# A change to a kernel

A Trainium2 kernel in raw Bass. Each change is traced through the code before it is run; then its result is given, and at the end why.

## The inputs

From the reference program:

~~~python
kernel_name = 'mk_adj_preln_d2_adj_r2_4b2689'
~~~

The reference program's inputs, by name, type and shape:

~~~text
x: float32 [4096, 128]
adj: float32 [4096, 4096]
L0_gnn_kernel: float32 [128, 128]
L0_gnn_bias: float32 [128]
L0_gnn_beta: float32 [4096]
L1_gnn_W_msg: float32 [128, 128]
L1_gnn_b_msg: float32 [128]
L1_gnn_W_q: float32 [128, 128]
L1_gnn_W_k: float32 [128, 128]
L1_gnn_gate_bias: float32 []
L1_gnn_W_upd: float32 [256, 128]
L1_gnn_b_upd: float32 [128]
L1_gnn_ln_gamma: float32 [128]
L1_gnn_ln_beta: float32 [128]
~~~

## The kernel

This version passes the check below.

~~~python
import concourse.bass as bass
from concourse import mybir
from contextlib import ExitStack
P = 128
N = 4096
F = 128
CHUNKS = N // P
BLOCKS = 4
W = N // BLOCKS
HALF = 512
SUBS = HALF // P
PAIRS = CHUNKS // 2
RING = 4
SIG_RING = 2
HI_RING = 4
LO_RING = 2
LAG = 3
GROUP = 8
LO_BY_POOL = [1, 3, 4, 6, 7]
LO_BY_DVE = []
SPLIT_IN_GROUP = sorted(LO_BY_POOL + LO_BY_DVE)
HI_BY_DVE = [1, 4, 6]
NATIVE_IN_GROUP = [k for k in range(GROUP) if k not in SPLIT_IN_GROUP]
NS, NN = len(SPLIT_IN_GROUP), len(NATIVE_IN_GROUP)
SPLIT0 = [c for c in range(CHUNKS) if c % GROUP in SPLIT_IN_GROUP]
NATIVE0 = [c for c in range(CHUNKS) if c % GROUP in NATIVE_IN_GROUP]
NSPLIT = len(SPLIT0)
POOL0 = [c for c in SPLIT0 if c % GROUP in LO_BY_POOL]
DVE0 = [c for c in SPLIT0 if c % GROUP in LO_BY_DVE]
DVE1 = [c for c in range(CHUNKS) if c % GROUP in HI_BY_DVE]
ACT1 = [c for c in range(CHUNKS) if c not in DVE1]
LN_EPS = 1e-5
F32 = mybir.dt.float32
F32R = mybir.dt.float32r
ALU = mybir.AluOpType
ACT = mybir.ActivationFunctionType
class Slots:
    def __init__(self, start, project, residual, shift, relu, turn, turned, message, msg_copy, msg_lo,
                 msg_turn, m_hi, m_lo):
        self.start, self.project, self.residual, self.shift, self.relu = start, project, residual, shift, relu
        self.turn, self.turned, self.message, self.msg_copy, self.msg_lo = turn, turned, message, msg_copy, msg_lo
        self.msg_turn, self.m_hi, self.m_lo = msg_turn, m_hi, m_lo
IN_LAYER0 = Slots([1, 15], project=0, residual=3, shift=5, relu=5, turn=4, turned=7, message=6, msg_copy=9,
                  msg_lo=10, msg_turn=8, m_hi=11, m_lo=12)
IN_LAYER1 = Slots([1, 12], project=0, residual=1, shift=2, relu=3, turn=4, turned=5, message=6, msg_copy=7,
                  msg_lo=8, msg_turn=8, m_hi=9, m_lo=10)
FIN_START = [3, 13]
FIN_START_LAST = [0, 1]
(SL_UPDATE, SL_SUM, SL_FRELU, SL_FSTATS, SL_FSHIFT, SL_FNORM) = 1, 2, 3, 4, 6, 7
SL_Q, SL_Q_HI, SL_Q_LO = 24, 25, 26
def gnn_kernel(nc, x, adj_t, weights, rows, cols, out):
    ctx = ExitStack()
    with ctx:
        def sb(name, shape, dt=F32):
            return ctx.enter_context(nc.sbuf_tensor(name, shape, dt))
        def pb(name, shape):
            return ctx.enter_context(nc.psum_tensor(name, shape, F32))
        def sem(name):
            return ctx.enter_context(nc.semaphore(name))
        adj = sb("adj", [P, RING, 2, W])
        sig = sb("sig", [P, SIG_RING, W])
        tile_hi = sb("tile_hi", [P, HI_RING, W], F32R)
        tile_lo = sb("tile_lo", [P, LO_RING, W], F32R)
        h_f32 = sb("h_f32", [P, len(NATIVE0), F])
        HQ = max(2 * W, NSPLIT * F)
        hq_hi = sb("hq_hi", [P, HQ], F32R)
        hq_lo = sb("hq_lo", [P, HQ], F32R)
        x1 = sb("x1", [P, CHUNKS, F])
        u1 = sb("u1", [P, CHUNKS, F])
        msg_hi = sb("msg_hi", [P, CHUNKS, F], F32R)
        msg_lo = sb("msg_lo", [P, CHUNKS, F], F32R)
        msgt_hi = sb("msgt_hi", [P, N], F32R)
        msgt_lo = sb("msgt_lo", [P, N], F32R)
        deg_block = sig[:, 1, :]
        agg_sb = sb("agg_sb", [P, W])
        node_a = sb("node_a", [P, SUBS, F])
        node_b = sb("node_b", [P, HALF])
        msgt_f = sb("msgt_f", [P, HALF])
        node_c = sb("node_c", [P, HALF])
        fin_rows = [node_a[:, :, :], msgt_f[:, :].rearrange("p (a f) -> p a f", a=SUBS)]
        fin_out = [node_b[:, :], node_c[:, :]]
        w_sb = sb("w_sb", [P, 6, F])
        W0, WMSG, WU_H, WU_A, WQ_T, WK_T = (w_sb[:, k, :] for k in range(6))
        rows_sb = sb("rows_sb", [P, 4 * F + 1])
        BIAS0, B_UPD, GAMMA, BETA_LN = (rows_sb[:, k * F:(k + 1) * F] for k in range(4))
        GATE_BIAS = rows_sb[:, 4 * F:4 * F + 1]
        cols_sb = sb("cols_sb", [P, CHUNKS + 1])
        B_MSG = cols_sb[:, CHUNKS:CHUNKS + 1]
        g_hi = sb("g_hi", [P, F], F32R)
        g_lo = sb("g_lo", [P, F], F32R)
        ident = sb("ident", [P, P])
        ones = sb("ones", [P, 1])
        minus_half = sb("minus_half", [P, GROUP])
        eps = sb("eps", [P, GROUP])
        stats_sb = sb("stats_sb", [P, 2 * SUBS, 6])
        mean_var_sb = sb("mean_var_sb", [P, 2 * SUBS, 2])
        ve_sb = sb("ve_sb", [P, 3, 2 * SUBS])
        def ln_half(hb):
            rows_h = slice(hb * SUBS, (hb + 1) * SUBS)
            return (stats_sb[:, rows_h, :], mean_var_sb[:, rows_h, :], ve_sb[:, 0, rows_h], ve_sb[:, 1, rows_h],
                    ve_sb[:, 2, rows_h])
        def ln_group(g):
            room = agg_sb[:, 11 * GROUP * g:11 * GROUP * (g + 1)]
            return (room[:, 0:6 * GROUP].rearrange("p (k s) -> p k s", s=6),
                    room[:, 6 * GROUP:8 * GROUP].rearrange("p (k s) -> p k s", s=2),
                    room[:, 8 * GROUP:9 * GROUP], room[:, 9 * GROUP:10 * GROUP], room[:, 10 * GROUP:11 * GROUP])
        inv_deg = sb("inv_deg", [P, W // P])
        agg_ps = pb("agg_ps", [P, W])
        logit_ps = pb("logit_ps", [P, 2, W])
        deg_sum = logit_ps[:, :, :]
        scr = pb("scr", [P, W])
        SCR0, SCR1 = scr[:, 0:HALF], scr[:, HALF:W]
        x_landed = [sem(f"x_landed{g}") for g in range(CHUNKS // GROUP)]
        w_landed = sem("w_landed")
        rows_landed = sem("rows_landed")
        cols_landed = sem("cols_landed")
        adj_landed = [sem(f"adj_landed{r}") for r in range(RING)]
        consts_ready = sem("consts_ready")
        ident_zeroed = sem("ident_zeroed")
        ident_ready = sem("ident_ready")
        bn_done = sem("bn_done")
        stats_ready = sem("stats_ready")
        eps_added = sem("eps_added")
        rstd_ready = sem("rstd_ready")
        shift_ready = sem("shift_ready")
        h_ready = sem("h_ready")
        h_hi_ready = sem("h_hi_ready")
        h_lo_ready = sem("h_lo_ready")
        bias_added = sem("bias_added")
        g_ready = sem("g_ready")
        g_hi_ready = sem("g_hi_ready")
        g_lo_ready = sem("g_lo_ready")
        diagonal_set = sem("diagonal_set")
        deg_added = sem("deg_added")
        deg_done = sem("deg_done")
        adj_hi_ready = sem("adj_hi_ready")
        adj_lo_pool = sem("adj_lo_pool")
        adj_lo_dve = sem("adj_lo_dve")
        adj_used = sem("adj_used")
        sum_copied = sem("sum_copied")
        projected = sem("projected")
        inv_ready = sem("inv_ready")
        x1_ready = sem("x1_ready")
        h2_ready = sem("h2_ready")
        h2_turned = sem("h2_turned")
        h2t_ready = sem("h2t_ready")
        msgt_ready = sem("msgt_ready")
        msgt_copied = sem("msgt_copied")
        u1_ready = sem("u1_ready")
        msgt_split = sem("msgt_split")
        msg_turned = sem("msg_turned")
        msg_hi_ready = sem("msg_hi_ready")
        msg_split = sem("msg_split")
        q_ready = sem("q_ready")
        q_hi_ready = sem("q_hi_ready")
        q_lo_ready = sem("q_lo_ready")
        logit_ready = sem("logit_ready")
        sig_ready = sem("sig_ready")
        squared = sem("squared")
        gate_ready = sem("gate_ready")
        gate_hi_act = sem("gate_hi_act")
        gate_hi_dve = sem("gate_hi_dve")
        gate_lo_ready = sem("gate_lo_ready")
        gate_used = sem("gate_used")
        updated = sem("updated")
        summed = sem("summed")
        frelu_ready = sem("frelu_ready")
        norm_ready = sem("norm_ready")
        scaled = sem("scaled")
        out_stored = sem("out_stored")
        N_GROUPS = CHUNKS // GROUP
        HALVES = 2 * BLOCKS
        def sub(ap, e):
            return ap[:, e * P:(e + 1) * P]
        def half(ap, k):
            return ap[:, k * HALF:(k + 1) * HALF]
        def h_split(c, part):
            return part[:, SPLIT0.index(c) * F:(SPLIT0.index(c) + 1) * F]
        def half_nodes(ap, b, hb):
            return ap[:, bass.ds(b * (W // P) + hb * SUBS, SUBS), :]
        def half_cols(ap, b, hb):
            return ap[:, bass.ds(b * W + hb * HALF, HALF)]
        def pair_of(c):
            return (c // 2) % RING
        def landed(eng, layer, b, c):
            eng.wait_ge(adj_landed[pair_of(c)],
                        (b + layer * BLOCKS) * (16 * PAIRS // RING) + 16 * (c // 2 // RING + 1))
        def diagonal_ready(eng, b, c):
            landed(eng, 0, b, c)
            eng.wait_ge(diagonal_set, b * PAIRS + c // 2 + 1)
        def place_free(eng, b, s, ring, first):
            if s >= ring:
                eng.wait_ge(adj_used, b * CHUNKS + SPLIT0[s - ring] + 1)
            elif not first:
                eng.wait_ge(adj_used, (b - 1) * CHUNKS + SPLIT0[s - ring] + 1)
        def wait_adj_lo(eng, b, c):
            if c in POOL0:
                eng.wait_ge(adj_lo_pool, b * len(POOL0) + POOL0.index(c) + 1)
            else:
                eng.wait_ge(adj_lo_dve, b * len(DVE0) + DVE0.index(c) + 1)
        def wait_gate_hi(eng, b, c):
            if c in ACT1:
                eng.wait_ge(gate_hi_act, b * len(ACT1) + ACT1.index(c) + 1)
            else:
                eng.wait_ge(gate_hi_dve, b * len(DVE1) + DVE1.index(c) + 1)
        def prev(b, c, back, first):
            if first and c < back:
                return None
            return b * CHUNKS + (c - back + 1)
        block = ctx.enter_context(nc.Block())
        @block.sync
        def _(sp):
            def load(layer, b, p, first=False):
                done = b * CHUNKS + 2 * (p - RING) + 2
                if first and p < RING and layer == 1:
                    done += BLOCKS * CHUNKS
                if layer == 0 and not first:
                    done = sp.snap(done)
                if layer == 0 and (p >= RING or not first) or layer == 1 and first and p < RING:
                    sp.wait_ge(adj_used, done)
                    sp.wait_ge(deg_added, done)
                elif layer == 1:
                    sp.wait_ge(gate_lo_ready, done)
                src = adj_t[bass.ds(b, 1), p].rearrange("o p g i -> (o p) g i")
                sp.dma_start(adj[:, p % RING, :, :], src).then_inc(adj_landed[p % RING], 16)
            for p in range(PAIRS):
                for g in (2 * p, 2 * p + 1) if 2 * p < N_GROUPS else ():
                    sp.dma_start(x1[:, g * GROUP:(g + 1) * GROUP, :], x[g]).then_inc(x_landed[g], 16)
                load(0, 0, p, first=True)
            with sp.Fori(1, BLOCKS) as b:
                for p in range(PAIRS):
                    load(0, b, p)
            for p in range(PAIRS):
                load(1, 0, p, first=True)
            def store(b, hb):
                sp.wait_ge(scaled, 3 * (2 * b + hb + 1))
                dst = out[bass.ds(2 * b + hb, 1)].rearrange("o p n -> (o p) n")
                sp.dma_start(dst, fin_out[hb]).then_inc(out_stored, 16)
            with sp.Fori(1, BLOCKS) as b:
                for p in range(PAIRS):
                    load(1, b, p)
                    for hb in range(2):
                        if p == (FIN_START[hb] + SL_FNORM + 3) // 2 + RING:
                            store(b - 1, hb)
            for hb in range(2):
                store(BLOCKS - 1, hb)
            sp.wait_ge(out_stored, 16 * HALVES)
        @block.tensor
        def _(pe):
            def split_products(dst, w_hi, w_lo, m_hi, m_lo, start, stop, before_lo=None):
                for k, (wt, mv) in enumerate([(w_hi, m_hi), (w_lo, m_hi), (w_hi, m_lo)]):
                    if k == 2 and before_lo is not None:
                        before_lo()
                    for hf in range(2):
                        mm = pe.matmul(half(dst, hf), wt, mv(hf), start=start and k == 0, stop=stop and k == 2)
                return mm
            pe.wait_ge(w_landed, 16)
            pe.matmul(SCR0[:, 0:F], WQ_T, WK_T, start=True, stop=True).then_inc(g_ready, 1)
            def tile0(b, c, first):
                if first and c % GROUP == 0:
                    pe.wait_ge(h_ready, c // GROUP + 1)
                    pe.wait_ge(h_lo_ready, c // GROUP + 1)
                start, stop = c == 0, c == CHUNKS - 1
                if c in NATIVE0:
                    diagonal_ready(pe, b, c)
                    for hf in range(2):
                        if start and not first:
                            pe.wait_ge(sum_copied, 2 * (b - 1) + hf + 1)
                        mm = pe.matmul(half(agg_ps, hf), h_f32[:, NATIVE0.index(c), :],
                                       half(adj[:, pair_of(c), c % 2, :], hf), start=start, stop=stop)
                else:
                    s = SPLIT0.index(c)
                    if start and not first:
                        pe.wait_ge(sum_copied, 2 * b)
                    pe.wait_ge(adj_hi_ready, b * NSPLIT + s + 1)
                    mm = split_products(agg_ps, h_split(c, hq_hi), h_split(c, hq_lo),
                                        lambda hf: half(tile_hi[:, s % HI_RING, :], hf),
                                        lambda hf: half(tile_lo[:, s % LO_RING, :], hf), start, stop,
                                        lambda: wait_adj_lo(pe, b, c))
                mm.then_inc(adj_used, 1)
            def epilogue0(b, slot, sl):
                for hb in range(2):
                    at, r = slot - sl.start[hb], 2 * b + hb
                    if at == sl.project:
                        pe.wait_ge(sum_copied, 2 * b + 2)
                        if hb == 0:
                            pe.wait_ge(deg_done, b + 1)
                        if not (isinstance(b, int) and b == 0 and hb == 0):
                            pe.wait_ge(msg_split, r)
                            pe.wait_ge(msgt_copied, 2 * r)
                        else:
                            pe.wait_ge(g_lo_ready, 1)
                        if hb == 0:
                            for e in range(W // P):
                                pe.matmul(SCR1[:, e:e + 1], sub(deg_block, e), ones[:, 0:1], start=True, stop=True)
                        for e in range(SUBS):
                            mm = pe.matmul(sub(SCR0, e), sub(agg_sb, hb * SUBS + e), W0, start=True, stop=True)
                        mm.then_inc(projected, 1)
                    if at == sl.turn:
                        pe.wait_ge(h2_ready, r + 1)
                        for e in range(SUBS):
                            mm = pe.transpose(sub(SCR0, e), node_a[:, e, :], ident[:, :])
                        mm.then_inc(h2_turned, 1)
                    if at == sl.message:
                        pe.wait_ge(h2t_ready, r + 1)
                        pe.matmul(SCR1, WMSG, node_b[:, :], start=True, stop=True).then_inc(msgt_ready, 1)
                        for e in range(SUBS):
                            mm = pe.matmul(sub(SCR0, e), sub(node_b, e), WU_H, start=True, stop=True)
                        mm.then_inc(msgt_ready, 1)
                    if at == sl.msg_turn:
                        pe.wait_ge(u1_ready, r + 1)
                        pe.wait_ge(msgt_copied, 2 * (r + 1))
                        for e in range(SUBS):
                            mm = pe.transpose(sub(SCR0, e), sub(msgt_f, e), ident[:, :])
                        mm.then_inc(msg_turned, 1)
            def query(b_next):
                for k, (wt, mv) in enumerate([(g_hi, msgt_hi), (g_lo, msgt_hi), (g_hi, msgt_lo)]):
                    for hf in range(2):
                        mm = pe.matmul(half(scr, hf), wt[:, :], half_cols(mv, b_next, hf), start=k == 0, stop=k == 2)
                mm.then_inc(q_ready, 1)
            def logits(b, c, first):
                if c == 0:
                    pe.wait_ge(q_lo_ready, b + 1)
                if first and c in (0, 24, 28):
                    pe.wait_ge(msgt_split, HALVES if c == 28 else HALVES - 1 if c == 24 else HALVES - 2)
                free = prev(b, c, 2, first)
                if free is not None:
                    pe.wait_ge(sig_ready, free)
                par = b % 2
                split_products(logit_ps[:, c % 2, :], sub(msgt_hi, c), sub(msgt_lo, c),
                               lambda hf: half_cols(hq_hi, par, hf),
                               lambda hf: half_cols(hq_lo, par, hf), True, True).then_inc(logit_ready, 1)
            def aggregate(b, c, first):
                t = b * CHUNKS + c
                if c == 0:
                    pe.wait_ge(sum_copied, 2 * (BLOCKS + b))
                if first and c in (0, 24, 28):
                    pe.wait_ge(msg_split, HALVES if c == 28 else HALVES - 1 if c == 24 else HALVES - 2)
                wait_gate_hi(pe, b, c)
                split_products(agg_ps, msg_hi[:, c, :], msg_lo[:, c, :],
                               lambda hf: half(tile_hi[:, c % HI_RING, :], hf),
                               lambda hf: half(tile_lo[:, c % LO_RING, :], hf), c == 0, c == CHUNKS - 1,
                               lambda: pe.wait_ge(gate_lo_ready, t + 1)).then_inc(gate_used, 1)
            def epilogue1(b, slot, start=FIN_START):
                for hb in range(2):
                    at, r = slot - start[hb], 2 * b + hb
                    if at == SL_UPDATE:
                        pe.wait_ge(sum_copied, 2 * (BLOCKS + b + 1))
                        pe.wait_ge(q_lo_ready, b + 2)
                        for e in range(SUBS):
                            mm = pe.matmul(sub(half(scr, hb), e), sub(agg_sb, hb * SUBS + e), WU_A, start=True, stop=True)
                        mm.then_inc(updated, 1)
            for c in range(CHUNKS):
                tile0(0, c, True)
            pe.wait_ge(ident_ready, 1)
            with pe.Fori(1, BLOCKS) as b:
                for c in range(CHUNKS):
                    tile0(b, c, False)
                    epilogue0(b - 1, c, IN_LAYER0)
            pe.wait_ge(msg_split, HALVES - 2)
            query(0)
            for c in range(CHUNKS):
                logits(0, c, True)
                if c >= LAG:
                    aggregate(0, c - LAG, True)
                epilogue0(BLOCKS - 1, c, IN_LAYER1)
                if c == SL_Q:
                    pe.wait_ge(msg_split, HALVES)
                    query(1)
            with pe.Fori(1, BLOCKS) as b:
                for c in range(CHUNKS):
                    logits(b, c, False)
                    if c >= LAG:
                        aggregate(b, c - LAG, False)
                    else:
                        aggregate(b - 1, CHUNKS - LAG + c, False)
                    epilogue1(b - 1, c)
                    if c == SL_Q:
                        pe.wait_ge(summed, 2 * b)
                        query((b + 1) % BLOCKS)
            for c in range(CHUNKS - LAG, CHUNKS):
                aggregate(BLOCKS - 1, c, False)
            for slot in range(SL_FNORM + 2):
                epilogue1(BLOCKS - 1, slot, FIN_START_LAST)
        @block.scalar
        def _(act):
            act.dma_start(rows_sb[:, :], rows.partition_broadcast(P)).then_inc(rows_landed, 16)
            act.dma_start(cols_sb[:, :], cols).then_inc(cols_landed, 16)
            act.dma_start(w_sb[:, :, :], weights).then_inc(w_landed, 16)
            def h_group(g):
                _, _, _, rstd, shift = ln_group(g)
                act.wait_ge(shift_ready, g + 1)
                for k in range(GROUP):
                    c = g * GROUP + k
                    dst = (h_f32[:, NATIVE0.index(c), :] if c in NATIVE0
                           else u1[:, g * NS + SPLIT_IN_GROUP.index(k), :])
                    i = act.activation(dst, x1[:, c, :], ACT.Relu, bias=shift[:, k:k + 1], scale=rstd[:, k:k + 1])
                i.then_inc(h_ready, 1)
                act.wait_ge(h_ready, g + 1)
                act.activation(hq_hi[:, g * NS * F:(g + 1) * NS * F],
                               u1[:, g * NS:(g + 1) * NS, :].rearrange("p a f -> p (a f)"),
                               ACT.Copy).then_inc(h_hi_ready, 1)
            def adj_hi(b, c, first):
                s = SPLIT0.index(c)
                diagonal_ready(act, b, c)
                place_free(act, b, s, HI_RING, first)
                act.activation(tile_hi[:, s % HI_RING, :], adj[:, pair_of(c), c % 2, :],
                               ACT.Copy).then_inc(adj_hi_ready, 1)
            def copy_sums(done, count, halves=(0, 1)):
                act.wait_ge(done, count)
                for hf in halves:
                    act.activation(half(agg_sb, hf), half(agg_ps, hf), ACT.Copy).then_inc(sum_copied, 1)
            def epilogue0(b, slot, sl):
                for hb in range(2):
                    at, r = slot - sl.start[hb], 2 * b + hb
                    if at == sl.relu:
                        act.wait_ge(shift_ready, N_GROUPS + r + 1)
                        _, _, _, rstd, shift = ln_half(hb)
                        for e in range(SUBS):
                            i = act.activation(node_a[:, e, :], x1[:, bass.ds(b * (W // P) + hb * SUBS + e, 1), :],
                                               ACT.Relu, bias=shift[:, e:e + 1], scale=rstd[:, e:e + 1])
                        i.then_inc(h2_ready, 1)
                    if at == sl.turned:
                        act.wait_ge(h2_turned, r + 1)
                        act.activation(node_b[:, :], SCR0, ACT.Copy).then_inc(h2t_ready, 1)
                    if at == sl.msg_copy:
                        act.wait_ge(msgt_ready, 2 * r + 1)
                        act.activation(msgt_f[:, :], SCR1, ACT.Identity, bias=B_MSG).then_inc(msgt_copied, 1)
                        act.activation(half_cols(msgt_hi, b, hb), SCR1, ACT.Identity,
                                       bias=B_MSG).then_inc(msgt_copied, 1)
                    if at == sl.m_hi:
                        act.wait_ge(msg_turned, r + 1)
                        act.activation(half_nodes(msg_hi, b, hb),
                                       SCR0.rearrange("p (a f) -> p a f", a=SUBS), ACT.Copy).then_inc(msg_hi_ready, 1)
            def q_hi(b_next):
                act.wait_ge(q_ready, b_next + 1)
                act.activation(hq_hi[:, bass.ds((b_next % 2) * W, W)], scr[:, :], ACT.Copy).then_inc(q_hi_ready, 1)
            def square(b, c):
                landed(act, 1, b, c)
                pair = adj[:, pair_of(c), :, :]
                act.activation(pair, pair, ACT.Square).then_inc(squared, 1)
            def sigmoid(b, c, first):
                act.wait_ge(logit_ready, b * CHUNKS + c + 1)
                free = prev(b, c, SIG_RING, first)
                if free is not None:
                    act.wait_ge(gate_ready, free)
                if first and c == 1:
                    act.wait_ge(projected, HALVES - 1)
                act.activation(sig[:, c % SIG_RING, :], logit_ps[:, c % 2, :], ACT.Sigmoid,
                               bias=GATE_BIAS, scale=float(F) ** -0.5).then_inc(sig_ready, 1)
            def gate_hi(b, c, first=False):
                act.wait_ge(gate_ready, b * CHUNKS + c + 1)
                free = prev(b, c, HI_RING, first)
                if free is not None:
                    act.wait_ge(gate_used, free)
                act.activation(tile_hi[:, c % HI_RING, :], adj[:, pair_of(c), c % 2, :],
                               ACT.Copy).then_inc(gate_hi_act, 1)
            def epilogue1(b, slot, start=FIN_START):
                for hb in range(2):
                    at, r = slot - start[hb], 2 * b + hb
                    if at == SL_FRELU:
                        act.wait_ge(summed, r + 1)
                        act.activation(fin_rows[hb], fin_rows[hb], ACT.Relu).then_inc(frelu_ready, 1)
                    if at == SL_FNORM:
                        act.wait_ge(shift_ready, N_GROUPS + HALVES + r + 1)
                        _, _, _, rstd, shift = ln_half(hb)
                        for e in range(SUBS):
                            i = act.activation(sub(fin_out[hb], e), fin_rows[hb][:, e, :], ACT.Identity,
                                               bias=shift[:, e:e + 1], scale=rstd[:, e:e + 1])
                        i.then_inc(norm_ready, 1)
            h_group(0)
            for c in range(CHUNKS):
                if c in (2, 8, 16):
                    h_group(c // 8 + 1)
                if c == 5:
                    act.wait_ge(g_ready, 1)
                    act.activation(g_hi[:, :], SCR0[:, 0:F], ACT.Copy).then_inc(g_hi_ready, 1)
                if c in SPLIT0:
                    adj_hi(0, c, True)
            with act.Fori(1, BLOCKS) as b:
                for c in range(CHUNKS):
                    if c in SPLIT0:
                        adj_hi(b, c, False)
                    if c == 0:
                        copy_sums(adj_used, b * CHUNKS)
                    epilogue0(b - 1, c, IN_LAYER0)
            copy_sums(adj_used, BLOCKS * CHUNKS)
            act.wait_ge(rows_landed, 16)
            q_hi(0)
            square(0, 0)
            for c in range(CHUNKS):
                sigmoid(0, c, True)
                if c - 1 in ACT1:
                    gate_hi(0, c - 1, True)
                if c % 2 == 0 and c + 2 < CHUNKS:
                    square(0, c + 2)
                epilogue0(BLOCKS - 1, c, IN_LAYER1)
                if c == SL_Q_HI:
                    q_hi(1)
            with act.Fori(1, BLOCKS) as b:
                for c in range(CHUNKS):
                    if c == 0:
                        square(b, 0)
                    sigmoid(b, c, False)
                    if c - 1 in ACT1:
                        gate_hi(b, c - 1)
                    if c == 0 and CHUNKS - 1 in ACT1:
                        gate_hi(b - 1, CHUNKS - 1)
                    if c == LAG - 1:
                        copy_sums(gate_used, b * CHUNKS)
                    if c % 2 == 0 and c + 2 < CHUNKS:
                        square(b, c + 2)
                    epilogue1(b - 1, c)
                    if c == SL_Q_HI:
                        q_hi(b + 1)
                    if c == CHUNKS - 2:
                        act.wait_ge(out_stored, 32 * b)
            if CHUNKS - 1 in ACT1:
                gate_hi(BLOCKS - 1, CHUNKS - 1)
            copy_sums(gate_used, BLOCKS * CHUNKS)
            for slot in range(SL_FNORM + 2):
                epilogue1(BLOCKS - 1, slot, FIN_START_LAST)
        @block.vector
        def _(dve):
            dve.memset(ones[:, :], 1.0).then_inc(consts_ready, 1)
            dve.memset(minus_half[:, :], -0.5).then_inc(consts_ready, 1)
            dve.memset(eps[:, :], LN_EPS).then_inc(consts_ready, 1)
            def partial_stats(parts, ln):
                for k, part in enumerate(parts):
                    i = dve.bn_stats(ln[0][:, k, :], part)
                i.then_inc(bn_done, 1)
            def whole_stats(rows_n, ln):
                for k in range(rows_n):
                    i = dve.bn_aggr(ln[1][:, k, :], ln[0][:, k, :])
                i.then_inc(stats_ready, 1)
            def layer_stats(parts, n, ln):
                partial_stats(parts, ln)
                dve.wait_ge(bn_done, n + 1)
                whole_stats(len(parts), ln)
            def layer_shift(n, ln):
                dve.wait_ge(rstd_ready, n + 1)
                dve.scalar_tensor_tensor(out=ln[4], in0=ln[1][:, :, 0], scalar=-1.0,
                                         in1=ln[3], op0=ALU.mult, op1=ALU.mult).then_inc(shift_ready, 1)
            def x_stats(g):
                dve.wait_ge(x_landed[g], 16)
                layer_stats([x1[:, g * GROUP + k, :] for k in range(GROUP)], g, ln_group(g))
            def h_lo(g):
                dve.wait_ge(h_hi_ready, g + 1)
                cols_g = slice(g * NS * F, (g + 1) * NS * F)
                dve.tensor_tensor(hq_lo[:, cols_g], u1[:, g * NS:(g + 1) * NS, :].rearrange("p a f -> p (a f)"),
                                  hq_hi[:, cols_g].bitcast(F32), ALU.subtract).then_inc(h_lo_ready, 1)
            def set_diagonal(b, p):
                landed(dve, 0, b, 2 * p)
                if p // (W // P // 2) != b:
                    dve.sem_inc(diagonal_set, 1)
                    return
                for c in (2 * p, 2 * p + 1):
                    at = sub(adj[:, pair_of(c), c % 2, :], c % (W // P))
                    i = dve.scalar_tensor_tensor(out=at, in0=ident[:, :], scalar=cols_sb[:, c:c + 1], in1=at,
                                                 op0=ALU.mult, op1=ALU.add)
                i.then_inc(diagonal_set, 1)
                dve.wait_ge(diagonal_set, b * PAIRS + p + 1)
            def add_degrees(b, p):
                here = adj[:, p % RING, :, :]
                if p == 1:
                    if b:
                        dve.wait_ge(deg_done, b)
                    dve.tensor_tensor(deg_sum, adj[:, 0, :, :], here, ALU.add).then_inc(deg_added, 4)
                elif 1 < p < PAIRS - 1:
                    dve.wait_ge(deg_added, b * CHUNKS + 2 * p)
                    dve.tensor_tensor(deg_sum, deg_sum, here, ALU.add).then_inc(deg_added, 2)
                elif p == PAIRS - 1:
                    if b > 0:
                        dve.wait_ge(projected, 2 * b - 1)
                    dve.wait_ge(deg_added, (b + 1) * CHUNKS - 2)
                    dve.tensor_tensor(deg_block, deg_sum[:, 0, :], here[:, 0, :], ALU.add).then_inc(deg_added, 1)
                    dve.wait_ge(deg_added, (b + 1) * CHUNKS - 1)
                    dve.tensor_tensor(deg_block, deg_block, here[:, 1, :], ALU.add).then_inc(deg_added, 1)
                    dve.wait_ge(deg_added, (b + 1) * CHUNKS)
                    dve.tensor_tensor(deg_block, deg_sum[:, 1, :], deg_block, ALU.add).then_inc(deg_done, 1)
            def adj_lo(b, c):
                s = SPLIT0.index(c)
                dve.wait_ge(adj_hi_ready, b * NSPLIT + s + 1)
                place_free(dve, b, s, LO_RING, b == 0)
                dve.tensor_tensor(tile_lo[:, s % LO_RING, :], adj[:, pair_of(c), c % 2, :],
                                  tile_hi[:, s % HI_RING, :].bitcast(F32), ALU.subtract).then_inc(adj_lo_dve, 1)
            def epilogue0(b, slot, sl):
                for hb in range(2):
                    at, r = slot - sl.start[hb], 2 * b + hb
                    if at == sl.residual:
                        dve.wait_ge(projected, r + 1)
                        if hb == 0:
                            dve.reciprocal(inv_deg[:, :], SCR1[:, 0:W // P]).then_inc(inv_ready, 1)
                            dve.wait_ge(inv_ready, b + 1)
                            if b == 0:
                                dve.wait_ge(bias_added, N_GROUPS)
                        for e in range(SUBS):
                            c = b * (W // P) + hb * SUBS + e
                            i = dve.scalar_tensor_tensor(
                                out=x1[:, c, :], in0=sub(SCR0, e), scalar=inv_deg[:, hb * SUBS + e:hb * SUBS + e + 1],
                                in1=x1[:, c, :], op0=ALU.mult, op1=ALU.add)
                        i.then_inc(x1_ready, 1)
                        dve.wait_ge(x1_ready, r + 1)
                        layer_stats([x1[:, b * (W // P) + hb * SUBS + e, :] for e in range(SUBS)], N_GROUPS + r,
                                    ln_half(hb))
                    if at == sl.shift:
                        layer_shift(N_GROUPS + r, ln_half(hb))
                    if at == sl.msg_copy:
                        dve.wait_ge(msgt_ready, 2 * r + 2)
                        dve.tensor_tensor(half_nodes(u1, b, hb), SCR0.rearrange("p (a f) -> p a f", a=SUBS),
                                          B_UPD.unsqueeze(1).broadcast_to([P, SUBS, F]), ALU.add).then_inc(u1_ready, 1)
                    if at == sl.msg_lo:
                        dve.wait_ge(msgt_copied, 2 * (r + 1))
                        dve.tensor_tensor(half_cols(msgt_lo, b, hb), msgt_f[:, :],
                                          half_cols(msgt_hi, b, hb).bitcast(F32), ALU.subtract).then_inc(msgt_split, 1)
                    if at == sl.m_lo:
                        dve.wait_ge(msg_hi_ready, r + 1)
                        dve.tensor_tensor(half_nodes(msg_lo, b, hb), SCR0.rearrange("p (a f) -> p a f", a=SUBS),
                                          half_nodes(msg_hi, b, hb).bitcast(F32), ALU.subtract).then_inc(msg_split, 1)
            def q_lo(b_next):
                dve.wait_ge(q_hi_ready, b_next + 1)
                at = bass.ds((b_next % 2) * W, W)
                dve.tensor_tensor(hq_lo[:, at], scr[:, :], hq_hi[:, at].bitcast(F32),
                                  ALU.subtract).then_inc(q_lo_ready, 1)
            def gates(b, c):
                t = b * CHUNKS + c
                dve.wait_ge(squared, b * PAIRS + c // 2 + 1)
                dve.wait_ge(sig_ready, t + 1)
                g = adj[:, pair_of(c), c % 2, :]
                dve.tensor_tensor(g, g, sig[:, c % SIG_RING, :], ALU.mult).then_inc(gate_ready, 1)
            def stats_wait(b, slot):
                for hb in range(2):
                    if slot == FIN_START[hb] + SL_FSTATS + 1:
                        dve.wait_ge(bn_done, N_GROUPS + HALVES + 2 * b + hb + 1)
            def gate_hi(b, c, first=False):
                dve.wait_ge(gate_ready, b * CHUNKS + c + 1)
                free = prev(b, c, HI_RING, first)
                if free is not None:
                    dve.wait_ge(gate_used, free)
                dve.tensor_copy(tile_hi[:, c % HI_RING, :], adj[:, pair_of(c), c % 2, :]).then_inc(gate_hi_dve, 1)
            def gate_lo(b, c, first=False):
                wait_gate_hi(dve, b, c)
                free = prev(b, c, LO_RING, first)
                if free is not None:
                    dve.wait_ge(gate_used, free)
                dve.tensor_tensor(tile_lo[:, c % LO_RING, :], adj[:, pair_of(c), c % 2, :],
                                  tile_hi[:, c % HI_RING, :].bitcast(F32), ALU.subtract).then_inc(gate_lo_ready, 1)
            def epilogue1(b, slot, start=FIN_START):
                for hb in range(2):
                    at, r = slot - start[hb], 2 * b + hb
                    if at == SL_SUM:
                        dve.wait_ge(updated, r + 1)
                        dve.tensor_tensor(fin_rows[hb], half(scr, hb).rearrange("p (a f) -> p a f", a=SUBS),
                                          half_nodes(u1, b, hb), ALU.add).then_inc(summed, 1)
                    if at == SL_FSTATS:
                        dve.wait_ge(frelu_ready, r + 1)
                        partial_stats([fin_rows[hb][:, e, :] for e in range(SUBS)], ln_half(hb))
                        if isinstance(b, int):
                            dve.wait_ge(bn_done, N_GROUPS + HALVES + r + 1)
                            whole_stats(SUBS, ln_half(hb))
                    if at == SL_FSTATS + 1 and not isinstance(b, int):
                        whole_stats(SUBS, ln_half(hb))
                    if at == SL_FSHIFT:
                        layer_shift(N_GROUPS + HALVES + r, ln_half(hb))
            x_stats(0)
            x_stats(1)
            layer_shift(0, ln_group(0))
            dve.wait_ge(cols_landed, 16)
            dve.wait_ge(ident_ready, 1)
            x_stats(2)
            layer_shift(1, ln_group(1))
            set_diagonal(0, 0)
            x_stats(3)
            layer_shift(2, ln_group(2))
            h_lo(0)
            for b in range(BLOCKS):
                for c in range(CHUNKS):
                    if c % 2 == 0:
                        if b or c:
                            set_diagonal(b, c // 2)
                        add_degrees(b, c // 2)
                    if b == 0 and c == 2:
                        layer_shift(3, ln_group(3))
                    if b == 0 and c in (5, 11, 17):
                        h_lo(c // 6 + 1)
                    if b == 0 and c == 6:
                        dve.wait_ge(g_hi_ready, 1)
                        dve.tensor_tensor(g_lo[:, :], SCR0[:, 0:F], g_hi[:, :].bitcast(F32),
                                          ALU.subtract).then_inc(g_lo_ready, 1)
                    if c - 1 in DVE0:
                        adj_lo(b, c - 1)
                    if b:
                        epilogue0(b - 1, c, IN_LAYER0)
            q_lo(0)
            for c in range(CHUNKS):
                gates(0, c)
                if c >= 1:
                    gate_lo(0, c - 1, True)
                if c in DVE1:
                    gate_hi(0, c, True)
                epilogue0(BLOCKS - 1, c, IN_LAYER1)
                if c == SL_Q_LO:
                    q_lo(1)
            with dve.Fori(1, BLOCKS) as b:
                for c in range(CHUNKS):
                    stats_wait(b - 1, c)
                    gates(b, c)
                    if c >= 1:
                        gate_lo(b, c - 1)
                    else:
                        gate_lo(b - 1, CHUNKS - 1)
                    if c in DVE1:
                        gate_hi(b, c)
                    epilogue1(b - 1, c)
                    if c == SL_Q_LO:
                        q_lo(b + 1)
            gate_lo(BLOCKS - 1, CHUNKS - 1)
            for slot in range(SL_FNORM + 2):
                epilogue1(BLOCKS - 1, slot, FIN_START_LAST)
        @block.gpsimd
        def _(pool):
            pool.memset(ident[:, :], 0.0).then_inc(ident_zeroed, 1)
            pool.wait_ge(ident_zeroed, 1)
            pool.affine_select(out=ident[:, :], in_=ident[:, :], compare_op=ALU.not_equal, fill=1.0, base=0,
                               pattern=[[-1, P]], channel_multiplier=1).then_inc(ident_ready, 1)
            pool.wait_ge(consts_ready, 3)
            def inv_std(n, ln):
                rows_n = ln[2].shape[1]
                pool.wait_ge(stats_ready, n + 1)
                pool.tensor_tensor(ln[2], ln[1][:, :, 1], eps[:, 0:rows_n], ALU.add).then_inc(eps_added, 1)
                pool.wait_ge(eps_added, n + 1)
                pool.tensor_tensor(ln[3], ln[2], minus_half[:, 0:rows_n], ALU.pow).then_inc(rstd_ready, 1)
            def adj_lo(b, c, first):
                s = SPLIT0.index(c)
                pool.wait_ge(adj_hi_ready, b * NSPLIT + s + 1)
                place_free(pool, b, s, LO_RING, first)
                pool.tensor_tensor(tile_lo[:, s % LO_RING, :], adj[:, pair_of(c), c % 2, :],
                                   tile_hi[:, s % HI_RING, :].bitcast(F32), ALU.subtract).then_inc(adj_lo_pool, 1)
            for g in range(N_GROUPS):
                inv_std(g, ln_group(g))
            for c in range(CHUNKS):
                if c in POOL0:
                    adj_lo(0, c, True)
                if c % GROUP == GROUP - 1:
                    g = c // GROUP
                    pool.wait_ge(rows_landed, 16)
                    pool.wait_ge(h_ready, g + 1)
                    here = x1[:, g * GROUP:(g + 1) * GROUP, :]
                    pool.tensor_tensor(here, here, BIAS0.unsqueeze(1).broadcast_to([P, GROUP, F]),
                                       ALU.add).then_inc(bias_added, 1)
            with pool.Fori(1, BLOCKS) as b:
                for c in range(CHUNKS):
                    if c in POOL0:
                        adj_lo(b, c, False)
                    for hb in range(2):
                        if c == IN_LAYER0.start[hb] + IN_LAYER0.residual:
                            inv_std(N_GROUPS + 2 * (b - 1) + hb, ln_half(hb))
            for hb in range(2):
                inv_std(N_GROUPS + 2 * (BLOCKS - 1) + hb, ln_half(hb))
            def output_step(step, y, other, r):
                pool.tensor_tensor(y, y, other, [ALU.mult, ALU.add, ALU.add][step]).then_inc(scaled, 1)
                if step < 2:
                    pool.wait_ge(scaled, 3 * r + step + 1)
            with pool.Fori(0, BLOCKS) as b:
                for hb in range(2):
                    r = 2 * b + hb
                    inv_std(N_GROUPS + HALVES + r, ln_half(hb))
                    y = fin_out[hb].rearrange("p (a f) -> p a f", a=SUBS)
                    pool.wait_ge(norm_ready, r + 1)
                    output_step(0, y, GAMMA.unsqueeze(1).broadcast_to([P, SUBS, F]), r)
                    output_step(1, y, BETA_LN.unsqueeze(1).broadcast_to([P, SUBS, F]), r)
                    output_step(2, y, half_nodes(x1, b, hb), r)
def kernel(x, adj, L0_gnn_kernel, L0_gnn_bias, L0_gnn_beta, L1_gnn_W_msg, L1_gnn_b_msg, L1_gnn_W_q, L1_gnn_W_k,
           L1_gnn_gate_bias, L1_gnn_W_upd, L1_gnn_b_upd, L1_gnn_ln_gamma, L1_gnn_ln_beta):
    import numpy as _np
    import concourse.bacc as _bacc
    from concourse import mybir as _mybir
    from concourse.bass_utils import run_bass_kernel_spmd as _run
    a = _np.asarray
    groups = CHUNKS // GROUP
    arrays = {
        "in_x": a(x).reshape(groups, GROUP, P, F).transpose(0, 2, 1, 3),
        "in_adj_t": a(adj).reshape(BLOCKS, W, PAIRS, 2, P).transpose(0, 2, 4, 3, 1),
        "in_weights": _np.stack([a(L0_gnn_kernel), a(L1_gnn_W_msg), a(L1_gnn_W_upd)[:F], a(L1_gnn_W_upd)[F:],
                                 a(L1_gnn_W_q).T, a(L1_gnn_W_k).T], axis=1),
        "in_rows": _np.concatenate([a(L0_gnn_bias), a(L1_gnn_b_upd), a(L1_gnn_ln_gamma), a(L1_gnn_ln_beta),
                                    a(L1_gnn_gate_bias).reshape(1)]),
        "in_cols": _np.concatenate([a(L0_gnn_beta).reshape(CHUNKS, P).T, a(L1_gnn_b_msg).reshape(P, 1)], axis=1),
    }
    arrays = {k: _np.ascontiguousarray(v) for k, v in arrays.items()}
    nc = _bacc.Bacc("TRN2", target_bir_lowering=False, num_devices=1)
    args = [nc.dram_tensor(k, v.shape, _mybir.dt.from_np(v.dtype), kind="ExternalInput").ap()
            for k, v in arrays.items()]
    out = nc.dram_tensor("out_0", (2 * BLOCKS, P, HALF), _mybir.dt.float32, kind="ExternalOutput").ap()
    gnn_kernel(nc, *args, out)
    got = _run(nc, [arrays], core_ids=[0]).results[0]["out_0"]
    return got.reshape(2 * BLOCKS, P, SUBS, F).transpose(0, 2, 1, 3).reshape(N, F)
~~~

## The check

Each version is built for the chip and then run in the instruction-level simulator with its race detector on. The run must end, and the outputs must be finite and agree with the reference within bounds. A version can fail by a data race, a semaphore race, a deadlock, NaN or inf, wrong values, a read of memory that it has not written, or a refusal by the build. The simulator fills memory that was never written with NaN and refuses most reads of bytes that still belong to an earlier tile.

## Change 1, to the kernel above

~~~diff
--- before.py
+++ after.py
@@ -42,8 +42,8 @@
         self.msg_turn, self.m_hi, self.m_lo = msg_turn, m_hi, m_lo
 IN_LAYER0 = Slots([1, 15], project=0, residual=3, shift=5, relu=5, turn=4, turned=7, message=6, msg_copy=9,
                   msg_lo=10, msg_turn=8, m_hi=11, m_lo=12)
-IN_LAYER1 = Slots([1, 12], project=0, residual=1, shift=2, relu=3, turn=4, turned=5, message=6, msg_copy=7,
-                  msg_lo=8, msg_turn=8, m_hi=9, m_lo=10)
+IN_LAYER1 = Slots([1, 12], project=0, residual=1, shift=2, relu=2, turn=4, turned=4, message=6, msg_copy=6,
+                  msg_lo=7, msg_turn=8, m_hi=8, m_lo=9)
 FIN_START = [3, 13]
 FIN_START_LAST = [0, 1]
 (SL_UPDATE, SL_SUM, SL_FRELU, SL_FSTATS, SL_FSHIFT, SL_FNORM) = 1, 2, 3, 4, 6, 7
@@ -166,7 +166,9 @@
         summed = sem("summed")
         frelu_ready = sem("frelu_ready")
         norm_ready = sem("norm_ready")
+        residual_ready = sem("residual_ready")
         scaled = sem("scaled")
+        out_ready = sem("out_ready")
         out_stored = sem("out_stored")
         N_GROUPS = CHUNKS // GROUP
         HALVES = 2 * BLOCKS
@@ -223,9 +225,9 @@
                     sp.wait_ge(gate_lo_ready, done)
                 src = adj_t[bass.ds(b, 1), p].rearrange("o p g i -> (o p) g i")
                 sp.dma_start(adj[:, p % RING, :, :], src).then_inc(adj_landed[p % RING], 16)
+            for g in range(N_GROUPS):
+                sp.dma_start(x1[:, g * GROUP:(g + 1) * GROUP, :], x[g]).then_inc(x_landed[g], 16)
             for p in range(PAIRS):
-                for g in (2 * p, 2 * p + 1) if 2 * p < N_GROUPS else ():
-                    sp.dma_start(x1[:, g * GROUP:(g + 1) * GROUP, :], x[g]).then_inc(x_landed[g], 16)
                 load(0, 0, p, first=True)
             with sp.Fori(1, BLOCKS) as b:
                 for p in range(PAIRS):
@@ -233,14 +235,14 @@
             for p in range(PAIRS):
                 load(1, 0, p, first=True)
             def store(b, hb):
-                sp.wait_ge(scaled, 3 * (2 * b + hb + 1))
+                sp.wait_ge(out_ready, 2 * b + hb + 1)
                 dst = out[bass.ds(2 * b + hb, 1)].rearrange("o p n -> (o p) n")
                 sp.dma_start(dst, fin_out[hb]).then_inc(out_stored, 16)
             with sp.Fori(1, BLOCKS) as b:
                 for p in range(PAIRS):
                     load(1, b, p)
                     for hb in range(2):
-                        if p == (FIN_START[hb] + SL_FNORM + 3) // 2 + RING:
+                        if p == (FIN_START[hb] + SL_FNORM + 2) // 2 + RING:
                             store(b - 1, hb)
             for hb in range(2):
                 store(BLOCKS - 1, hb)
@@ -259,6 +261,7 @@
             def tile0(b, c, first):
                 if first and c % GROUP == 0:
                     pe.wait_ge(h_ready, c // GROUP + 1)
+                if first and c % GROUP == SPLIT_IN_GROUP[0]:
                     pe.wait_ge(h_lo_ready, c // GROUP + 1)
                 start, stop = c == 0, c == CHUNKS - 1
                 if c in NATIVE0:
@@ -320,7 +323,7 @@
                 mm.then_inc(q_ready, 1)
             def logits(b, c, first):
                 if c == 0:
-                    pe.wait_ge(q_lo_ready, b + 1)
+                    pe.wait_ge(q_hi_ready, b + 1)
                 if first and c in (0, 24, 28):
                     pe.wait_ge(msgt_split, HALVES if c == 28 else HALVES - 1 if c == 24 else HALVES - 2)
                 free = prev(b, c, 2, first)
@@ -329,7 +332,8 @@
                 par = b % 2
                 split_products(logit_ps[:, c % 2, :], sub(msgt_hi, c), sub(msgt_lo, c),
                                lambda hf: half_cols(hq_hi, par, hf),
-                               lambda hf: half_cols(hq_lo, par, hf), True, True).then_inc(logit_ready, 1)
+                               lambda hf: half_cols(hq_lo, par, hf), True, True,
+                               (lambda: pe.wait_ge(q_lo_ready, b + 1)) if c == 0 else None).then_inc(logit_ready, 1)
             def aggregate(b, c, first):
                 t = b * CHUNKS + c
                 if c == 0:
@@ -670,9 +674,9 @@
             x_stats(2)
             layer_shift(1, ln_group(1))
             set_diagonal(0, 0)
+            h_lo(0)
             x_stats(3)
             layer_shift(2, ln_group(2))
-            h_lo(0)
             for b in range(BLOCKS):
                 for c in range(CHUNKS):
                     if c % 2 == 0:
@@ -717,6 +721,14 @@
             gate_lo(BLOCKS - 1, CHUNKS - 1)
             for slot in range(SL_FNORM + 2):
                 epilogue1(BLOCKS - 1, slot, FIN_START_LAST)
+            for hb in range(2):
+                r = 2 * (BLOCKS - 1) + hb
+                y = fin_out[hb].rearrange("p (a f) -> p a f", a=SUBS)
+                dve.wait_ge(norm_ready, r + 1)
+                dve.tensor_tensor(y, y, GAMMA.unsqueeze(1).broadcast_to([P, SUBS, F]), ALU.mult).then_inc(scaled, 1)
+                dve.wait_ge(scaled, r + 1)
+                dve.wait_ge(residual_ready, r + 1)
+                dve.tensor_tensor(y, y, half_nodes(x1, BLOCKS - 1, hb), ALU.add).then_inc(out_ready, 1)
         @block.gpsimd
         def _(pool):
             pool.memset(ident[:, :], 0.0).then_inc(ident_zeroed, 1)
@@ -757,19 +769,26 @@
                             inv_std(N_GROUPS + 2 * (b - 1) + hb, ln_half(hb))
             for hb in range(2):
                 inv_std(N_GROUPS + 2 * (BLOCKS - 1) + hb, ln_half(hb))
-            def output_step(step, y, other, r):
-                pool.tensor_tensor(y, y, other, [ALU.mult, ALU.add, ALU.add][step]).then_inc(scaled, 1)
-                if step < 2:
-                    pool.wait_ge(scaled, 3 * r + step + 1)
-            with pool.Fori(0, BLOCKS) as b:
+            def residual_and_shift(b, hb):
+                pool.wait_ge(h2_ready, 2 * b + hb + 1)
+                pool.tensor_tensor(half_nodes(x1, b, hb), half_nodes(x1, b, hb),
+                                   BETA_LN.unsqueeze(1).broadcast_to([P, SUBS, F]), ALU.add).then_inc(residual_ready, 1)
+            with pool.Fori(0, BLOCKS - 1) as b:
                 for hb in range(2):
                     r = 2 * b + hb
                     inv_std(N_GROUPS + HALVES + r, ln_half(hb))
+                    residual_and_shift(b, hb)
                     y = fin_out[hb].rearrange("p (a f) -> p a f", a=SUBS)
                     pool.wait_ge(norm_ready, r + 1)
-                    output_step(0, y, GAMMA.unsqueeze(1).broadcast_to([P, SUBS, F]), r)
-                    output_step(1, y, BETA_LN.unsqueeze(1).broadcast_to([P, SUBS, F]), r)
-                    output_step(2, y, half_nodes(x1, b, hb), r)
+                    pool.tensor_tensor(y, y, GAMMA.unsqueeze(1).broadcast_to([P, SUBS, F]),
+                                       ALU.mult).then_inc(scaled, 1)
+                    pool.wait_ge(scaled, r + 1)
+                    pool.wait_ge(residual_ready, r + 1)
+                    pool.tensor_tensor(y, y, half_nodes(x1, b, hb), ALU.add).then_inc(out_ready, 1)
+            for hb in range(2):
+                residual_and_shift(BLOCKS - 1, hb)
+            for hb in range(2):
+                inv_std(N_GROUPS + HALVES + 2 * (BLOCKS - 1) + hb, ln_half(hb))
 def kernel(x, adj, L0_gnn_kernel, L0_gnn_bias, L0_gnn_beta, L1_gnn_W_msg, L1_gnn_b_msg, L1_gnn_W_q, L1_gnn_W_k,
            L1_gnn_gate_bias, L1_gnn_W_upd, L1_gnn_b_upd, L1_gnn_ln_gamma, L1_gnn_ln_beta):
     import numpy as _np
~~~

### Trace

1. The diff, hunk by hunk.
- `IN_LAYER1`: relu, turned, msg_copy, msg_lo, m_hi and m_lo move to earlier slots. Touches scr, node_a, node_b, msgt_f, msg_hi/lo.
- Two new semaphores: `residual_ready` and `out_ready`.
- SP issues all four x loads before the first adj load. `store` waits on `out_ready`, and its slot formula uses +2 in place of +3.
- PE `tile0` waits for `h_lo_ready` at the first split chunk of a group.
- PE `logits(b, 0)` starts on `q_hi_ready`; `q_lo_ready` moves in front of the third product. Touches hq_lo and logit_ps.
- DVE runs `h_lo(0)` before `x_stats(3)`.
- DVE scales and adds the residual for the last two halves.
- Pool adds beta into x1, then scales and adds for halves 0 to 5.

2. Do the earlier slots deadlock? With start 1, relu lands at slot 3, where DVE runs `layer_shift` after `gates(0, 3)` and `gate_lo(0, 2)`. ACT has by then issued `sigmoid(0, 3)` and `gate_hi(0, 2)`. `gate_lo(0, 2)` needs `gate_used` 1, and PE issues `aggregate(0, 0)` in slot 3 before its epilogue. The statistics came from slot 2, and Pool supplies rstd. At slot 5 ACT `turned` needs PE's transposes of slot 5. Ahead of them stand `logits(0, 5)`, needing `sig_ready` 4, and `aggregate(0, 2)`, needing `gate_lo_ready` 3 from DVE slot 3. At slot 7 msg_copy needs PE's message of slot 7, behind `aggregate(0, 4)`; gate 4 is a DVE hi copy in slot 4 and its lo is in slot 5. At slot 9 m_hi needs `msg_turn` of slot 9, whose `u1_ready` came in DVE slot 7. The start 12 half repeats this and ends at 21, before `SL_Q` = 24. No cycle.

3. Do those slots reuse scr too early? The transposes into SCR0 wait `h2_ready`, which follows `shift_ready` and DVE's residual reads. WU_H into SCR0 follows `h2t_ready`. `msg_turn` waits for both `u1_ready` and `msgt_copied` 2(r+1). `m_lo` waits `msg_hi_ready`, so ACT and DVE do not read SCR0 together. At msg_copy, ACT reads bank SCR1 and DVE reads bank SCR0. Closed by these waits.

4. x loads and stores. Each x load has its own `x_landed[g]`. The store slots are (3+7+2)//2+4 = 10 and (13+7+2)//2+4 = 15. The old formula gives 13//2+4 = 10 and 23//2+4 = 15, so they are the same slots. No effect.

5. Is `h_lo_ready` late enough? `SPLIT_IN_GROUP[0]` is 1. Chunk 0 of each group is native and reads `h_f32`, covered by `h_ready`. Chunk 1 is the first that reads hq_lo. DVE `h_lo(0)` waits `h_hi_ready` 1, which needs only `shift_ready` 1, produced before it. Closed.

6. `logits(b, 0)`: what did the removed wait cover besides hq_lo? hq_lo is guarded by `before_lo` at k == 2, and hq_hi by `q_hi_ready`. The destination is the remaining part: products 0 and 1 write `logit_ps[:, 0, :]` before `q_lo_ready`. In layer 0, `deg_sum = logit_ps[:, :, :]` is DVE's accumulator.
The last degree step for b = 3 is `add_degrees(3, 15)`, in DVE slot c = 30. It runs `dve.tensor_tensor(deg_block, deg_sum[:, 0, :], here[:, 0, :], ALU.add)` and reads exactly those two banks. DVE's `q_lo(0)` follows it in DVE order, so the old `q_lo_ready` 1 put this read before the PE write.

7. Is there another path from that DVE read to `logits(0, 0, True)`?
- PE waits after its tiles: `msg_split` 6, `q_hi_ready` 1 and `msgt_split` 6. `free` is None because c < 2.
- `msg_split` 6 is half b=2, hb=1: m_lo at slot 15+12 = 27. `msgt_split` 6 is slot 25. Both precede slot 30.
- `q_hi_ready` 1: ACT waits `q_ready` 1 (PE's own query) after `copy_sums(adj_used, 128)` and `rows_landed`.
- `adj_used` 128 needs `adj_hi` of chunks 30 and 31. These wait `diagonal_set` 3*16+15+1 = 64, which comes from `set_diagonal(3, 15)`, issued before `add_degrees(3, 15)`. It says nothing about the later add.
- `adj_lo` of chunk 31 is Pool's and waits for `adj_hi_ready` only.
- Pair 15 of b = 3 is loaded after `deg_added` 96+22+2 = 120. The add of step 6 is the one that moves the count from 126 to 127, so this load is no evidence.
- The layer 1 loads for p = 3 wait `deg_added` 128, but only `square` uses them first, and ACT issues `square(0, 0)` after `q_hi(0)`.
- PE's `deg_done` 4 wait is in `epilogue0(3, 1, IN_LAYER1)`, slot 1, after `logits(0, 0)`. Its `deg_done` 3 wait concerns b = 2.
No path is found. The first matmuls of `logits(0, 0)` and the DVE read of `deg_sum[:, 0, :]` are unordered, on the same bytes and banks 0 and 1 of the tensor. The Trainium skill's PSUM page says a TensorE write and a VectorE read in one bank and quadrant must be guarded by a semaphore.

8. Would timing hide it? After `diagonal_set` 64, DVE needs about one add of 1024 fp32 elements. PE needs two hi copies, two chunk products, the sum copies, the query and q_hi. In time the read very likely finishes first, so values stay right, but the order rests on duration only. The other deg reads: `deg_sum[:, 1, :]` is overwritten by `logits(0, 1)`, which follows the `q_lo_ready` wait inside `logits(0, 0)`. Those are closed. For b of 1 and above logit_ps slot 0 is guarded by `sig_ready` of two chunks before.

9. Output tail. `scaled` and `out_ready` are incremented by Pool for r = 0..5 and by DVE for 6 and 7. ACT waits `out_stored` 32*3 = 96 in the last trip before the tail norms, so all six earlier stores, and Pool's increments with them, precede `norm_ready` 7. DVE then waits `scaled` 7 and 8 on its own increments. No semaphore race. GAMMA on DVE is covered through ACT's `rows_landed` and `norm_ready`. Beta into x1 waits `h2_ready`, which follows the statistics and relu reads of x1. The final adds wait `residual_ready`. Arithmetic is unchanged: y*gamma + (x1+beta).

10. Pool order in the tail: `residual_and_shift(3, hb)` needs `h2_ready` 7 and 8, long done, then `inv_std` 18 and 19 serve DVE's shifts. DVE's own scaling comes after those shifts. No cycle. The operands are SBUF fp32 on both engines.

11. Weighing: the slot changes, the x1 beta fold and the tail close. The fault left is step 7: the wait moved from the head of `logits(0, 0)` was also what kept PE off DVE's degree accumulator. The forecast is a data race on logit_ps between PE and DVE. The doubt is only whether a gap that timing hides is reported.

Verdict before the run: it fails with a data race (chance of passing: 17 in 100).

### Result

The version failed with a data race.

~~~text
PsumBankConflict: PSUM bank conflict (core 0): PE WRITE(logit_ps) and the earlier DVE READ(logit_ps) both use PSUM bank 2, partitions 0-31, and nothing orders them: the earlier instruction is DVE instruction #273 and engine PE is only synchronized with DVE instructions through #272.
Prior Instruction I-3823 : DVE TensorTensor wait:S[deg_added]>=126 out=[dt.float32@sig_set+1024:[[2048, 128], [1, 1024]]] in=[dt.float32@logit_ps_set:[[2048, 128], [1, 1024]], dt.float32@adj_set+6144:[[8192, 128], [1, 1024]]] op=AluOpType.add  update:S[deg_added]++1
Current Instruction I-1039 :  PE Matmult wait:S[msgt_split]>=6 out=[dt.float32@logit_ps_set:[[2048, 128], [1, 512]]] in=[dt.float32r@hq_hi_set:[[2560, 128], [1, 512]], dt.float32r@msgt_hi_set:[[4096, 128], [1, 128]]] start_tensor_calc=True stop_tensor_calc=False tile_size=(128, 128) tile_position=(0, 0) 
~~~

## Trying a fix

Steps 6 and 7 found it: I-3823, waiting `deg_added` 126, reads `deg_sum[:, 0, :]` as DVE #273; I-1039, the first matmul of `logits(0, 0)`, overwrites it with PE synchronized only through #272. PE needs `deg_done` 4 there, which also covers the `deg_sum[:, 1, :]` read.

~~~diff
--- before.py
+++ after.py
@@ -325,4 +325,6 @@
                 if c == 0:
                     pe.wait_ge(q_hi_ready, b + 1)
+                    if first:
+                        pe.wait_ge(deg_done, BLOCKS)
                 if first and c in (0, 24, 28):
                     pe.wait_ge(msgt_split, HALVES if c == 28 else HALVES - 1 if c == 24 else HALVES - 2)
~~~

The fourth `deg_done` increment sits on DVE's last degree add, after both reads of `deg_sum`, so no write of `logits(0, 0)` can precede them. DVE reaches that add on `projected` 5, landed pairs and earlier layer 0 work, none of which needs a logits matmul, so no cycle forms. The hi products still precede the `q_lo_ready` wait. A second fault in the moved slots or output tail remains possible, but steps 2, 3, 9 and 10 hold. Chance of passing: 91 in 100.

The patched version passed the check.

The patched version passed, which confirms that the missing order was the fault and that the new wait closes no cycle; it was not run on a chip. The patch cures the fault. By the code, `deg_added` 127 would also do, though no run tried it: it covers the read of `deg_sum[:, 0, :]`, and `logits(0, 1)` already follows the `q_lo_ready` wait. Waiting for `deg_done` 4 also rules out any overlap of the first two products with the last two degree adds. The try's remark that step 9 holds needs one exception: beta is now added to x1 before the product joins, so the sum is the same in exact arithmetic but may round differently in fp32. No other place needs mending. No run tested the other hunks alone.

## Why change 1 failed

The rule is on the Trainium skill's PSUM page: a TensorE write and a VectorE read in one bank and quadrant need a semaphore between them. Before the change, `pe.wait_ge(q_lo_ready, b + 1)` at the head of `logits` supplied it, because `q_lo(0)` follows the degree adds on DVE.

On a chip, overlap would raise `PSUM_COLLISION`, but several PE and ACT stages separate the pair. Whether they ever meet is unclear and not run.

The trace in hindsight. The forecast was right. Step 7 decided it, after step 6 noticed that `deg_sum` occupies the destination. Both reach the right conclusion, and their counts hold: `msg_split` 6 at slot 27, `msgt_split` 6 at slot 25, `diagonal_set` 64, the pair 15 load at `deg_added` 120, and the move from 126 to 127. One detail of step 7 is false: Pool's `adj_lo` of chunk 31 does not wait for `adj_hi_ready` only, since `place_free` also waits for `adj_used`. PE raises that count, so it does not order the degree add. Step 9's "Arithmetic is unchanged" is also too strong, because the order of the two fp32 additions changed.

The first result settles the doubt in step 11: the checker reports a missing order as such. Step 8's view that the read finishes first in time stays an estimate that the message does not measure. The patched version kept the hunks of steps 2 to 5, 9 and 10 and passed, so the check found no fault in them together; none was tested alone.

To carry over. When a wait is moved past the first write of a tensor, list what else it ordered, including another engine's last access of the same bytes, or in PSUM of the same bank and quadrant, under an alias such as `deg_sum`, and trace the remaining waits back to that exact instruction rather than to its neighbour.
